# A change to a kernel

A Trainium2 kernel in Tile. Each change is traced through the code before it is run; then its result is given, and at the end why.

## The inputs

From the reference program:

~~~python
kernel_name = 'mk_conv_seq_d1_conv_nchw512_10f044'
def setup_inputs(seed: int = 0):
    np.random.seed(seed)
    _w = jnp.asarray
    def _rec_inputs():
        import jax
        import jax.numpy as jnp
        _gk = jax.random.key(seed)
        x = 7.22e-05 + 1 * jax.random.normal(jax.random.fold_in(_gk, 1), (16, 512, 32, 32), jnp.float32)
        return x
    x = _rec_inputs()
    def _L0_conv_setup():
        import jax, jax.numpy as jnp
        import numpy as np
        NUM_HEADS = 4
        NUM_GROUPS = 8
        EPS = 1e-05
        key = jax.random.key(seed)
        ks = jax.random.split(key, 4)
        b, c, h, w = (16, 512, 32, 32)
        x = jax.random.normal(ks[0], (b, c, h, w), dtype=jnp.float32)
        norm_gamma = jnp.ones((c,), dtype=jnp.float32)
        norm_beta = jnp.zeros((c,), dtype=jnp.float32)
        qkv_w = jax.random.normal(ks[1], (3 * c, c), dtype=jnp.float32) * c ** (-0.5)
        qkv_b = jnp.zeros((3 * c,), dtype=jnp.float32)
        proj_w = jax.random.normal(ks[2], (c, c), dtype=jnp.float32) * c ** (-0.5)
        proj_b = jnp.zeros((c,), dtype=jnp.float32)
        return {'x': x, 'norm_gamma': norm_gamma, 'norm_beta': norm_beta, 'qkv_w': qkv_w, 'qkv_b': qkv_b, 'proj_w': proj_w, 'proj_b': proj_b}
    _L0_conv_all = _L0_conv_setup()
    _L0_conv_in = {k: v for k, v in _L0_conv_all.items() if k in ('norm_gamma', 'norm_beta', 'qkv_w', 'qkv_b', 'proj_w', 'proj_b', )}
    del _L0_conv_all
    return {
        "x": x,
        "L0_conv_norm_gamma": _L0_conv_in["norm_gamma"],
        "L0_conv_norm_beta": _L0_conv_in["norm_beta"],
        "L0_conv_qkv_w": _L0_conv_in["qkv_w"],
        "L0_conv_qkv_b": _L0_conv_in["qkv_b"],
        "L0_conv_proj_w": _L0_conv_in["proj_w"],
        "L0_conv_proj_b": _L0_conv_in["proj_b"],
    }
~~~

## The kernel

This version passes the check below. Parts that the changes do not touch are left out, as marked.

~~~python
import heapq
import math
from contextlib import ExitStack, nullcontext
import concourse.bass as bass
import concourse.tile as tile
from concourse import mybir
from concourse.bass import ds, ts
from concourse.masks import make_identity
from concourse._compat import with_exitstack
F32 = mybir.dt.float32
F32R = mybir.dt.float32r
I32 = mybir.dt.int32
AF = mybir.ActivationFunctionType
ALU = mybir.AluOpType
AX = mybir.AxisListType
P = 128
HEADS = 4
GROUPS = 8
EPS = 1e-5
BLK = 32
HALF = 512
C12 = 4096.0
DOWN = 1.0 - 2.0**-13
UP = 1.0 + 1.0 / C12
SEED = -C12 / (C12 + 1.0)
LIMIT = 1e20
def plain(t):
    return t.bitcast(F32)
class Norm:
    def __init__(self, nc, gn, ps, avg, neghalf, gamma, beta, ncc, n, tags=("acc", "acc")):
        self.tags = tags
        self.nc, self.gn, self.ps, self.avg, self.neghalf = nc, gn, ps, avg, neghalf
        self.gamma, self.beta, self.ncc, self.n = gamma, beta, ncc, n
        self.pin = lambda ins: ins
    def chunk(self, mv, x, c):
        for step in self.chunk_steps(mv, x, c):
            step()
    def chunk_steps(self, mv, x, c):
        nc = self.nc
        st = self.gn.tile([P, self.n // HALF, 6], F32, tag="st", name="st")
        def half(h):
            return nc.vector.bn_stats(st[:, h, :], x[:, ts(h, HALF)])
        def whole():
            return nc.vector.bn_aggr(mv[:, c, :], st.rearrange("p h s -> p (h s)"))
        return [lambda h=h: half(h) for h in range(self.n // HALF)] + [whole]
    def group(self, mv, first=0):
        for step in self.group_steps(mv, first):
            step()
        return self.result
    def group_steps(self, mv, first=0, sign=1.0):
        nc, gn, k = self.nc, self.gn, mv.shape[1]
        t = {}
        def tile_(n):
            t[n] = gn.tile([P, k], F32, tag=n, name=n)
            return t[n]
        def bank(n):
            tag = self.tags[n == "pv"]
            t[n] = self.ps.tile([P, HALF], F32, tag=tag, name=n)[:, :k]
            return t[n]
        def scale():
            ins = nc.vector.tensor_mul(tile_("sc"), t["rstd"], self.gamma[:, first : first + k])
            self.result = t["mu"], t["sc"]
            return ins
        return [
            lambda: nc.tensor.matmul(bank("pm"), self.avg, mv[:, :, 0], start=True, stop=True),
            lambda: nc.vector.tensor_sub(tile_("d"), mv[:, :, 0], t["pm"]),
            lambda: nc.vector.tensor_mul(tile_("d2"), t["d"], t["d"]),
            lambda: nc.vector.tensor_add(tile_("vv"), t["d2"], mv[:, :, 1]),
            lambda: nc.vector.tensor_scalar_mul(tile_("mu"), t["pm"], sign),
            lambda: nc.tensor.matmul(bank("pv"), self.avg, t["vv"], start=True, stop=True),
            lambda: nc.vector.tensor_scalar_add(tile_("ve"), t["pv"], EPS),
            lambda: nc.gpsimd.tensor_tensor(
                tile_("rstd"), t["ve"], self.neghalf[:, :k], ALU.pow
            ),
            scale,
        ]
    def shift(self, mu, sc, first=0):
        nc, k = self.nc, mu.shape[1]
        t = self.gn.tile([P, k], F32, tag="t", name="t")
        self.pin(nc.vector.tensor_mul(t, mu, sc))
        sh = self.gn.tile([P, k], F32, tag="sh", name="sh")
        self.pin(nc.vector.tensor_sub(sh, self.beta[:, first : first + k], t))
        return sh
    def apply(self, xn, x, sc, sh, c, on_scalar):
        i = slice(c, c + 1)
        if on_scalar:
            return self.nc.scalar.activation(
                xn, x, AF.Identity, bias=sh[:, i], scale=sc[:, i]
            )
        return self.nc.vector.tensor_scalar(xn, x, sc[:, i], sh[:, i], ALU.mult, ALU.add)
@with_exitstack
def attention_block(
    ctx: ExitStack,
    tc: tile.TileContext,
    x: bass.AP,
# ... lines 96 to 103 left out
):
    nc = tc.nc
    B, C, N = x.shape
    NCC = C // P
    NH2 = N // HALF
    NB = N // P
    GC = C // GROUPS
    SCALE = 1.0 / math.sqrt(C // HEADS)
    assert C // HEADS == P and P % GC == 0 and GC % 32 == 0 and NCC == 4 and NH2 == 2
    dims = (B, C, N, NCC, NH2, NB, GC, SCALE)
    const = ctx.enter_context(tc.tile_pool(name="const", bufs=1))
    avg = const.tile([P, P], F32, name="avg")
    neghalf = const.tile([P, NCC], F32, name="neghalf")
    gamma_sb = const.tile([P, NCC], F32, name="gamma_sb")
    beta_sb = const.tile([P, NCC], F32, name="beta_sb")
    qkb_sb = const.tile([P, 2 * NCC], F32, name="qkb_sb")
    vb_sb = const.tile([P, NCC], F32, name="vb_sb")
    projb_sb = const.tile([P, NCC], F32, name="projb_sb")
    flag = const.tile([1, 1], I32, name="flag")
# ... lines 123 to 126 left out
    redo = nc.values_load(flag[0:1, 0:1], min_val=0, max_val=1,
                          skip_runtime_bounds_check_because="a comparison's result: 0 or 1")
    with tc.If(redo > 0, label="redo"):
        with ExitStack() as general:
            general_path(general, tc, x, sources, out, consts, dims)
class Job:
    def __init__(self, name, needs, first, second, finish, passes, whole=False):
        self.name, self.needs, self.whole = name, needs, whole
        self.first, self.second, self.finish = first, second, finish
        self.behind, self.hold, self.lets_go, self.over, self.held = None, False, False, False, None
        self.cost = 0.857 * passes if whole else 3 * 0.227 * passes
AHEAD = 2
BANKS = 6
LAG = 4
SPLIT = (1,)
NEGATIVE = (0, 2, 3)
UNITS = tuple((2 * j + half + 2, ("w", j, half)) for j in range(8) for half in range(2)), (
    (4, ("w", 0, 0)), (5, ("w", 0, 1)), (6, ("w", 2, 0)), (7, ("w", 2, 1)),
    (8, ("w", 3, 0)), (9, ("w", 3, 1)), (9, ("d", 1, 0)), (9, ("s", 1, 0)),
    (10, ("d", 1, 1)), (10, ("s", 1, 1)),
    (11, ("w", 4, 0)), (12, ("w", 4, 1)), (13, ("h", 1, 0)), (13, ("h", 1, 1)),
    (14, ("w", 5, 0)), (15, ("w", 5, 1)), (16, ("w", 6, 0)), (17, ("w", 6, 1)),
    (18, ("w", 7, 0)), (19, ("w", 7, 1)),
)
ENDS = [{kind_j for _, kind_j in units[:2]} for units in UNITS], [
    {kind_j for _, kind_j in units[-2:]} for units in UNITS]
SUM_COST = 0.857 - len(SPLIT) / 8 * (0.857 - 3 * 0.227)
ORDERS = ((1, 4, 6, 2, 5, 7, 3), (1, 6, 7, 5, 3, 4, 2))
TOGETHER = ((1,), (6,), (7, 5), (3, 4), (2,))
CHAIN = (1, 6, 5, 3)
BEFORE = {p: (-1.0 / UP) ** i for i, p in enumerate(CHAIN)}
AFTER = {p: (-UP) ** i for i, p in enumerate(CHAIN)}
ADDS_TO = {1: ("c11",), 2: ("c11",), 6: ("c21",), 7: ("c21", "c22"), 4: ("c21",), 5: ("c22",),
           3: ("c12",)}
FACTOR_A = {1: "a11", 2: "a12", 3: "s4", 4: "a22", 5: "s1", 6: "s2", 7: "s3"}
FACTOR_B = {1: "b11", 2: "b21", 3: "b22", 4: "t4", 5: "t1", 6: "t2", 7: "t3"}
SUMS_A = (("s1", "+", "a21", "a22"), ("s2", "-", "s1", "a11"), ("s3", "-", "a11", "a21"),
          ("s4", "-", "a12", "s2"))
SUMS_B = {"t1": ("b12", "b11"), "t2": ("b22", "t1"), "t3": ("b22", "b12"), "t4": ("t2", "b21")}
def fast_path(ctx, tc, x, sources, out, consts, flag, dims):
    nc = tc.nc
    B, C, N, NCC, NH2, NB, GC, SCALE = dims
    gamma, beta, qkv_wT, qk_b, v_b, proj_wT, proj_b = sources
    avg, neghalf, gamma_sb, beta_sb, qkb_sb, vb_sb, projb_sb = consts
    DRAM, PSUM = bass.MemoryType.DRAM, bass.MemoryType.PSUM
    KAPPA = SCALE * UP**3
    KC = NCC // 2
    one = ctx.enter_context(tc.tile_pool(name="one", bufs=1))
    big = ctx.enter_context(tc.tile_pool(name="big", bufs=37))
    lpool = ctx.enter_context(tc.tile_pool(name="l", bufs=1))
    vpool = ctx.enter_context(tc.tile_pool(name="v", bufs=NB - len(SPLIT)))
    wpool = ctx.enter_context(tc.tile_pool(name="w", bufs=6))
    ypool = ctx.enter_context(tc.tile_pool(name="y", bufs=5))
    gn = ctx.enter_context(tc.tile_pool(name="gn", bufs=2))
    dpool = ctx.enter_context(tc.tile_pool(name="rows", bufs=4, space=DRAM))
    kept = ctx.enter_context(tc.tile_pool(name="kept", bufs=1, space=DRAM))
    ps = ctx.enter_context(tc.tile_pool(name="ps", bufs=1, space=PSUM))
    ps_o = ctx.enter_context(tc.tile_pool(name="ps_o", bufs=1, space=PSUM))
    banks_in_turn = list(range(BANKS))
    def new_bank(name, hold=False):
        k = banks_in_turn.pop(0)
        if not hold:
            banks_in_turn.append(k)
        return ps.tile([P, HALF], F32, tag=f"acc{k}", name=name), k
    def let_go(k):
        banks_in_turn.append(k)
    latest = {}
    def pin(ins):
        latest[ins.ins.engine] = tc.keep_in_program_order(ins)
        return ins
    act, dve, pool, sp, pe = nc.scalar, nc.vector, nc.gpsimd, nc.sync, nc.tensor
    def whole_tile(name, dtype=F32):
        return big.tile([P, N], dtype, tag="big", name=name)
    def upper(h, a, on_scalar=False):
        if on_scalar:
            pin(act.mul(h, a, DOWN))
        else:
            pin(dve.tensor_scalar_mul(h, a, DOWN))
    done = set()
    def parts(key, a, side, on_scalar=False):
        t = [whole_tile(f"{'_'.join(map(str, key))}_{i}", F32R) for i in range(3)]
        return t, part_steps(t, a, side, on_scalar, key)
# ... lines 209 to 211 left out
        def last():
            pin(dve.scalar_tensor_tensor(r, sf, -C12, hf, ALU.mult, ALU.add))
            done.add(key)
# ... lines 215 to 226 left out
    for key in ([("qk", p, g) for p in ORDERS[0] for g in range(2)]
                + [(k, i) for k in ("v", "proj") for i in range(NCC)]):
        n = "kept_" + "_".join(map(str, key))
        kept_w[key] = kept.tile([P, 3 * HALF], F32, tag=n, name=n)
    def new_w(b, key):
        t = wpool.tile([P, 3 * HALF], F32R, tag="w", name=f"w_{b}_{'_'.join(map(str, key))}")
        wt[b, key] = [t[:, ts(i, HALF)] for i in range(3)]
        return plain(t)
    def load_w(b, key):
        pin(sp.dma_start(new_w(b, key), kept_w[key]))
        done.add(("w", b, key))
    def load_raw(key, t, eng=None):
        site, m = key
        raw_w[key] = t
        if site == "v":
            pin((eng or sp).dma_start(t, qkv_wT[ts(m, P), 2 * C : 3 * C]))
        else:
            pin((eng or sp).dma_start(
                t.rearrange("p (c n) -> p c n", c=NCC),
                proj_wT.rearrange("(c p) n -> p c n", p=P)[:, :, ts(m, P)],
            ))
        done.add(("raw", key))
    def load_factors(g, eng=None):
        src = qkv_wT.rearrange("(c p) n -> p c n", p=P)
        t = [whole_tile(f"blocks_{g}_{i}") for i in range(4)]
        for i, name in enumerate(("a11", "a12", "a21", "a22", "s1", "s2", "s3", "s4")):
            raw_w[name, g] = t[i // 2][:, ts(i % 2, HALF)]
            if i < 4:
                for w in range(2):
                    m = w * HEADS + 2 * g + i // 2
                    pin((eng or sp).dma_start(
                        raw_w[name, g][:, ts(w, KC * P)].rearrange("p (c n) -> p c n", c=KC),
                        src[:, ds(KC * (i % 2), KC), ts(m, P)],
                    ))
    def factor_sums(g):
        def sum_(to, sign, i, j):
            f = dve.tensor_add if sign == "+" else dve.tensor_sub
            pin(f(raw_w[to, g], raw_w[i, g], raw_w[j, g]))
        def scale(p):
            t = raw_w[FACTOR_A[p], g]
            pin(act.mul(t, t, BEFORE[p]))
        return ([lambda s=s: sum_(*s) for s in SUMS_A]
                + [lambda p=p: scale(p) for p in CHAIN[1:]])
    def make_w(b, key, on_scalar=True):
        full_w[b, key] = new_w(b, key)
        source = (FACTOR_A[key[1]], key[2]) if key[0] == "qk" else key
        return part_steps(wt[b, key], lambda: raw_w[source], "w", on_scalar, ("w", b, key))
    def keep_w(b, key):
        pin(pool.dma_start(kept_w[key], full_w.pop((b, key))))
    begun, in_chain = set(), {}
    raw_b, part_b, qkr, qp, kp, vs, os_, op = {}, {}, {}, {}, {}, {}, {}, {}
    def qk_job(b, p, pair):
        g, w = divmod(pair, 2)
        key, name = ("qk", p, g), FACTOR_B[p]
        def a(k, c):
            return wt[b, key][k][:, ts(w * KC + c, P)]
        def moving(k, c):
            return part_b[b, name][k][:, ts(c, HALF)]
        def first():
            return [(a(1, c), moving(2, c)) for c in range(KC)]
        def second():
            return [(a(k, c), moving(k // 2, c)) for c in range(KC) for k in (0, 2)]
        def finish(bank):
            if (b, w, 2 * g) not in qkr:
                for h in (2 * g, 2 * g + 1):
                    qkr[b, w, h] = whole_tile(f"qk_{b}_{w}_{h}")
            scale = AFTER.get(p, -1.0 if p == 4 else 1.0)
            for name in ADDS_TO[p]:
                row, half = int(name[1]) - 1, int(name[2]) - 1
                c = qkr[b, w, 2 * g + row][:, ts(half, HALF)]
                m = w * HEADS + 2 * g + row
                if (b, pair, name) not in begun:
                    begun.add((b, pair, name))
                    pin(act.activation(c, bank, AF.Identity, bias=qkb2[:, m : m + 1],
                                       scale=scale))
                elif abs(scale) == 1.0:
                    (pin(dve.tensor_add(c, c, bank)) if scale > 0 else
                     pin(dve.tensor_sub(c, c, bank)))
                else:
                    pin(dve.scalar_tensor_tensor(c, bank, scale, c, ALU.mult, ALU.add))
            done.add(("qk", b, p, pair))
        job = Job(("qk", b, p, pair), [("w", b, key), ("xp", b, name)], first, second, finish, KC)
        i = CHAIN.index(p) if p in CHAIN else -1
        if i >= 0:
            job.hold, job.lets_go = True, i == len(CHAIN) - 1
            job.behind = in_chain.get((b, pair))
            in_chain[b, pair] = job
        return job
    def whole_qk_job(b, w, h, half):
        m = w * HEADS + h
        def second():
            return [(raw_w[f"a{h % 2 + 1}{c // KC + 1}", h // 2][:, ts(w * KC + c % KC, P)],
                     x_of(b, c, half)) for c in range(NCC)]
        def finish(bank):
            if half == 0:
                qkr[b, w, h] = whole_tile(f"qk_{b}_{w}_{h}")
            pin(act.activation(qkr[b, w, h][:, ts(half, HALF)], bank, AF.Identity,
                               bias=qkb2[:, m : m + 1], scale=1.0 / UP))
            done.add(("qkw", b, w, h, half))
        return Job(("qkw", b, w, h, half), [("xn", b, c, half) for c in range(NCC)], None, second,
                   finish, NCC, True)
    again = {}
    def load_again(b, m, half):
        t = again[b, m, half] = ypool.tile([P, HALF], F32, tag="y", name=f"y_{b}_{m}_{half}")
        pin(pool.dma_start(t, x[b, ts(m, P), ts(half, HALF)]))
    def proj_job(b, m, half):
        i = ts(half, HALF)
        key = ("proj", m)
        def w(k, c):
            return wt[b + 1, key][k][:, ts(c, P)]
        def first():
            return [(w(1, c), op[b, c][2][:, i]) for c in range(NCC)]
        def second():
            return [(w(k, c), op[b, c][k // 2][:, i]) for c in range(NCC) for k in (0, 2)]
        def finish(bank):
            assert ("pb", m) in done
            t = again.pop((b, m, half))
            pin(dve.scalar_tensor_tensor(t, bank, pb2[:, m : m + 1], t, ALU.add, ALU.add))
            pin((sp if b == B - 1 else pool).dma_start(out[b, ts(m, P), i], t))
        return Job(("proj", b, m, half), [("w", b + 1, key)] + [("op", b, c) for c in range(NCC)],
                   first, second, finish, NCC)
    def v_job(b, j):
        whole = b == 0
        def w(k, c):
            return wt[b, ("v", c)][k]
        def block(c):
            return f"b{c // KC + 1}{j // (NB // 2) + 1}"
        i = lambda c: ds(c % KC * HALF + j % (NB // 2) * P, P)
        def first():
            return [(part_b[b, block(c)][2][:, i(c)], w(1, c)) for c in range(NCC)]
        def second():
            if whole:
                return [(raw_b[b, block(c)][:, i(c)], raw_w["v", c]) for c in range(NCC)]
            return [(part_b[b, block(c)][k // 2][:, i(c)], w(k, c))
                    for c in range(NCC) for k in (0, 2)]
        def finish(bank):
            if whole:
                vs[b, j] = (vpool.tile([P, C], F32, tag="vp00" if j in SPLIT else "v",
                                       bufs=1 if j in SPLIT else None, name=f"v_{b}_{j}"))
                pin(act.copy(vs[b, j], bank))
            elif j in SPLIT:
                vp[b, j] = [vpool.tile([P, C], F32R, tag=f"vp{SPLIT.index(j)}{i}", bufs=1,
                                       name=f"vp_{b}_{j}_{i}") for i in range(3)]
                vs[b, j] = whole_tile(f"v_{b}_{j}")[:, :C]
                pin(act.mul(vs[b, j], bank, UP))
                z = start["v", b, NB - 1] - 4
                spread(z, z + 6, part_steps(vp[b, j], lambda: vs[b, j], "w", True, ("vp", b, j)))
            else:
                vs[b, j] = vpool.tile([P, C], F32, tag="v", name=f"v_{b}_{j}")
                pin(act.mul(vs[b, j], bank, -UP if j in NEGATIVE else 1.0))
        half = j // (NB // 2)
        needs = [("xn", b, c, half) for c in range(NCC)] if whole else [
            k for c in range(NCC) for k in (("w", b, ("v", c)), ("xp", b, block(c)))]
        return Job(("v", b, j), needs, first, second, finish, NCC, whole)
    pt, tot, po, ep, vp = {}, {}, {}, {}, {}
    def score_job(b, h, j, half):
        i = ts(half, HALF)
        def finish(bank):
            if half == 0:
                pt[b, h, j] = whole_tile(f"p_{b}_{h}_{j}")
            pin(act.activation(pt[b, h, j][:, i], bank, AF.Exp, scale=KAPPA))
        def first():
            return [(kp[b, h][1][:, ts(j, P)], qp[b, h][2][:, i])]
        def second():
            return [(kp[b, h][k][:, ts(j, P)], qp[b, h][k // 2][:, i]) for k in (0, 2)]
        return Job(("att", b, h, j, half), [("qp", b, h), ("kp", b, h)], first, second, finish, 1)
    def split_exponentials(b, h, j):
        ep[b, h, j], steps = parts(("ep", b, h, j), lambda: pt[b, h, j], "x", True)
        return steps
    def sum_up(b, h, kind, j, half):
        i = ts(half, HALF)
        unit = b, h, kind, j, half
        first, last = (unit[2:] in ends[b > 0] for ends in ENDS)
        if first:
            po[half] = ps_o.tile([P, HALF], F32, tag=f"o{half}", name=f"po_{b}_{h}_{half}")
        def add(w, m, stop=False):
            pin(pe.matmul(po[half], w, m, start=first, stop=stop, skip_group_check=True))
        if kind == "w":
            add(vs[b, j][:, ts(h, P)], pt[b, h, j][:, i], last)
        elif kind == "s":
            pin(act.mul(po[half], po[half], SEED))
        else:
            assert {("ep", b, h, j), ("vp", b, j)} <= done, unit
            for k in (1,) if kind == "d" else (0, 2):
                add(vp[b, j][k][:, ts(h, P)], ep[b, h, j][2 if k == 1 else k // 2][:, i])
        if last:
            if half == 0:
                os_[b, h] = whole_tile(f"o_{b}_{h}")
            pin(act.copy(os_[b, h][:, i], po[half]))
            done.add(("o", b, h, half))
    def running_sum(b, h, j):
        if j == 0:
            return
        t = pt[b, h, j]
        if j == 1:
            tot[b, h] = whole_tile(f"tot_{b}_{h}")
            pin(dve.tensor_add(tot[b, h], pt[b, h, 0], t))
        else:
            pin(dve.tensor_add(tot[b, h], tot[b, h], t))
        if j == NB - 1 and (b, h) != (B - 1, HEADS - 1):
            denominators(b, h)
    spans = one.tile([BLK, B * HEADS], F32, name="spans")
    rinv = {}
    def sums_over_keys(b, h):
        turned = whole_tile(f"tt_{b}_{h}")
        pin(dve.transpose(turned, tot.pop((b, h))))
        part = lpool.tile([P, N // BLK], F32, tag="part", name=f"part_{b}_{h}")
        pin(dve.tensor_reduce(part, turned.rearrange("p (c m) -> p c m", m=BLK), AX.X, ALU.add))
        l = lpool.tile([BLK, 4, BLK], F32, tag="l", name=f"l_{b}_{h}")
        pin(dve.tensor_add(l[:, 0, :], part[ts(0, BLK), :], part[ts(1, BLK), :]))
        pin(dve.tensor_add(l[:, 1, :], part[ts(2, BLK), :], part[ts(3, BLK), :]))
        pin(dve.tensor_add(l[:, 2, :], l[:, 0, :], l[:, 1, :]))
        return l
    def span(b, h, l, r):
        worst = lpool.tile([BLK, BLK], F32, tag="worst", name=f"worst_{b}_{h}")
        i = b * HEADS + h
        pin(dve.scalar_tensor_tensor(
            worst, l, 1.0, r, ALU.mult, ALU.max, accum_out=spans[:, i : i + 1]
        ))
    def denominators(b, h):
        l = sums_over_keys(b, h)
        pin(dve.transpose(l[:, 3, :], l[:, 2, :]))
        r = lpool.tile([BLK, BLK], F32, tag="r", bufs=2, name=f"r_{b}_{h}")
        pin(dve.reciprocal(r, l[:, 3, :]))
        row = dpool.tile([1, N], F32, tag="row", name=f"row_{b}_{h}")
        pin(pool.dma_start(row.rearrange("o (c i) -> (o c) i", i=BLK), r))
        span(b, h, l[:, 3, :], r)
        rinv[b, h] = whole_tile(f"rinv_{b}_{h}")
        pin(pool.dma_start(rinv[b, h], row.to_broadcast((P, N))))
    def divide(b, h):
        o = os_[b, h]
        assert {("o", b, h, 0), ("o", b, h, 1)} <= done
        pin(dve.scalar_tensor_tensor(o, o, UP**2 if b else UP, rinv.pop((b, h)), ALU.mult, ALU.mult))
        done.add(("o", b, h))
    norm = {}
    def x_of(b, c, half):
        return raw_b[b, f"b{c // KC + 1}{half + 1}"][:, ts(c % KC, HALF)]
    def load_x(b, c, half, eng=None):
        name = f"b{c // KC + 1}{half + 1}"
        if (b, name) not in raw_b:
            raw_b[b, name] = whole_tile(f"x_{b}_{name}")
        pin((eng or pool).dma_start(x_of(b, c, half), x[b, ts(c, P), ts(half, HALF)]))
    def chunk_steps(b, c):
        if c == 0:
            norm[b] = gn.tile([P, NCC, 2], F32, tag="mv", name=f"mv_{b}")
        mv = norm[b]
        st = gn.tile([P, NH2, 6], F32, tag="st", name=f"st_{b}_{c}")
        def half(i):
            pin(dve.bn_stats(st[:, i, :], x_of(b, c, i)))
        def both():
            pin(dve.bn_aggr(mv[:, c, :], st.rearrange("p h s -> p (h s)")))
        return [lambda i=i: half(i) for i in range(NH2)] + [both]
    def group_steps(b, k=None):
        k = k or slice(0, NCC)
        n = k.stop - k.start
        t = {}
        def small(name):
            t[name] = gn.tile([P, n], F32, tag=f"{name}{n}", name=f"{name}_{b}_{k.start}")
            return t[name]
        def bank(name, columns):
            a = new_bank(f"{name}_{b}_{k.start}")[0][:, :n]
            t[name] = a
            pin(pe.matmul(a, avg, columns, start=True, stop=True))
        def about():
            mv = norm[b]
            pin(dve.tensor_sub(small("d"), mv[:, k, 0], t["pm"]))
            pin(dve.tensor_mul(small("d2"), t["d"], t["d"]))
            pin(dve.tensor_add(small("vv"), t["d2"], mv[:, k, 1]))
            pin(dve.tensor_copy(small("mu"), t["pm"]))
        def root():
            pin(dve.tensor_scalar_add(small("ve"), t["pv"], EPS))
            pin(pool.tensor_tensor(small("rstd"), t["ve"], neghalf[:, :n], ALU.pow))
        def scale():
            pin(dve.tensor_mul(small("sc"), t["rstd"], gamma_sb[:, k]))
            pin(dve.tensor_mul(small("t"), t["mu"], t["sc"]))
            pin(dve.tensor_sub(small("sh"), beta_sb[:, k], t["t"]))
            for c in range(n):
                norm[b, k.start + c] = t["sc"][:, c : c + 1], t["sh"][:, c : c + 1]
        return [
            lambda: bank("pm", norm[b][:, k, 0]), about, lambda: bank("pv", t["vv"]), root, scale,
        ]
    def normalise(b, c, half, on_scalar=False):
        sc, sh = norm[b, c]
        t = x_of(b, c, half)
        if on_scalar:
            pin(act.activation(t, t, AF.Identity, bias=sh, scale=sc))
        else:
            pin(dve.tensor_scalar(t, t, sc, sh, ALU.mult, ALU.add))
        done.add(("xn", b, c, half))
    def x_sum(b, name):
        i, j = (raw_b[b, k] for k in SUMS_B[name])
        raw_b[b, name] = whole_tile(f"x_{b}_{name}")
        pin(dve.tensor_sub(raw_b[b, name], i, j))
    def x_parts(b, name, on_scalar=False):
        if name[0] == "b":
            row, half = int(name[1]) - 1, int(name[2]) - 1
            assert all(("xn", b, KC * row + c, half) in done for c in range(KC))
        part_b[b, name], steps = parts(("xp", b, name), lambda: raw_b[b, name], "x", on_scalar)
        return steps
    def qk_parts(b, h, on_scalar=False):
        if b == 0 and h < 2:
            assert all(("qkw", b, w, h, i) in done for w in range(2) for i in range(NH2)), (b, h)
        else:
            pairs = [h // 2 * 2 + w for w in range(2)]
            assert all(("qk", b, p, pair) in done for p in ORDERS[b > 0] for pair in pairs), (b, h)
        qp[b, h], first = parts(("qp", b, h), lambda: qkr[b, 0, h], "x", on_scalar)
        kp[b, h], second = parts(("kp", b, h), lambda: qkr[b, 1, h], "w", on_scalar)
        return [s for two in zip(first, second) for s in two]
    def o_parts(b, h, on_scalar=False):
        assert ("o", b, h) in done
        op[b, h], steps = parts(("op", b, h), lambda: os_[b, h], "x", on_scalar)
        return steps
    names = []
    for b in range(B):
        names += [("v", b, j) for j in range(NB)]
        if b == 0:
            names += [("qkw", b, w, h, half)
                      for h in range(2) for w in range(2) for half in range(NH2)]
        if b == 0:
            names += [("qk", b, p, pair) for p in ORDERS[0] for pair in (2, 3)]
        else:
            names += [("qk", b, p, pair) for ps_ in TOGETHER for pair in range(NCC) for p in ps_]
        if b:
            names += [("proj", b - 1, m, half) for m in range(NCC) for half in range(NH2)]
        names += [("att", b, h, j, half)
                  for h in range(HEADS) for j in range(NB) for half in range(NH2)]
    make = {"v": v_job, "qkw": whole_qk_job, "qk": qk_job, "proj": proj_job, "att": score_job}
    jobs = [make[n[0]](*n[1:]) for n in names]
    begins, now = [], 0.0
    for job in jobs:
        begins.append(now)
        now += job.cost + (SUM_COST if job.name[0] == "att" else 0.0)
    begins.append(now)
    start = dict(zip(names, begins))
    needed = {n: begins[max(0, i - AHEAD)] for i, n in enumerate(names)}
    tasks, count = [], [0]
    def at(time, step):
        count[0] += 1
        heapq.heappush(tasks, (time, count[0], step))
    def spread(a, z, steps):
        for i, s in enumerate(steps):
            at(a + (z - a) * i / len(steps), s)
    def lazily(make_steps, n, *args):
        held = []
        def step(i):
            if i == 0:
                held.extend(make_steps(*args))
                assert len(held) == n, (len(held), n)
            held[i]()
        return [lambda i=i: step(i) for i in range(n)]
    def run_tasks(until):
        while tasks and tasks[0][0] <= until:
            heapq.heappop(tasks)[2]()
    def head(b, h):
        if h < HEADS:
            return start["att", b, h, 0, 0]
        return start["v", b + 1, 0] if b + 1 < B else begins[-1]
    FETCH = 9.0
    for n in names:
        kind, b, *rest = n
        due = needed[n] - FETCH
        if kind == "v" and b and rest[0] == 0:
            for c in range(NCC):
                if b == 1:
                    at(due - 30 + 5 * c, lambda c=c: load_raw(("v", c), whole_tile(f"rv_{c}")[:, :HALF]))
                    spread(due - 20 + 5 * c, due - 16 + 5 * c, lazily(make_w, 3, 1, ("v", c)))
                    at(due - 14 + 5 * c, lambda c=c: keep_w(1, ("v", c)))
                else:
                    at(due, lambda b=b, c=c: load_w(b, ("v", c)))
        elif kind == "qk" and b and rest[1] in (0, 2):
            at(due, lambda b=b, p=rest[0], g=rest[1] // 2: load_w(b, ("qk", p, g)))
        elif kind == "proj" and rest[1] == 0:
            key = ("proj", rest[0])
            if b == 0:
                at(due - 14, lambda key=key: load_raw(key, whole_tile(f"rp_{key[1]}")[:, :HALF]))
                at(due - 1, lambda m=rest[0]: projection_bias(m))
                spread(due, due + 2, lazily(make_w, 3, 1, key))
                at(due + 5, lambda key=key: keep_w(1, key))
            else:
                at(due, lambda b=b, key=key: load_w(b + 1, key))
    at(-60, lambda: [load_raw(("v", c), ypool.tile([P, HALF], F32, tag="y", name=f"rv0_{c}"))
                     for c in range(NCC)])
    at(-50, lambda: load_factors(0))
    at(-45, lambda: load_factors(1))
    first_qk = start["qk", 0, ORDERS[0][0], 2]
    need_sum = {4: ("t1", "t2", "t4"), 7: ("t3",)}
    steps, late = [], []
    for i, p in enumerate(ORDERS[0]):
        to = steps if i < 5 else late
        to += [lambda n=n: x_sum(0, n) for n in need_sum.get(p, ())]
        if i == 1:
            to += factor_sums(1)
        to += lazily(x_parts, 3, 0, FACTOR_B[p], True)
        to += lazily(make_w, 3, 0, ("qk", p, 1))
        to.append(lambda p=p: keep_w(0, ("qk", p, 1)))
    spread(-2.0, -1.0, steps[:14])
    spread(11.0, 46.0, steps[14:])
    spread(first_qk - 3, first_qk + 5, late)
    steps = factor_sums(0)
    for i, p in enumerate(ORDERS[0]):
        steps += lazily(make_w, 3, 0, ("qk", p, 0))
        steps.append(lambda p=p: keep_w(0, ("qk", p, 0)))
    spread(22.0, 48.0, steps[:16])
    spread(start["att", 0, 0, 0, 0] + 8, start["att", 0, 3, 0, 0] + 12, steps[16:])
    last_x = {}
    def last_loads():
        t = raw_w["last"] = whole_tile("last_w")[:, :C]
        pin(sp.dma_start(t, proj_wT[ts(HEADS - 1, P), :]))
        for m in range(NCC):
            last_x[m] = whole_tile(f"last_x_{m}")
            pin(pool.dma_start(last_x[m], x[B - 1, ts(m, P), :]))
    for b in range(B):
        if b:
            t0, t1, t2, t3 = (head(b - 1, h) for h in range(HEADS))
            for c in range(NCC):
                for half in range(NH2):
                    at(t0 + 2 + c, lambda c=c, b=b, half=half: load_x(b, c, half))
                u = t0 + 4 * (b == 1) + 3 * c
                spread(u + 12, u + 15, lazily(chunk_steps, 3, b, c))
            u = t1 + 6 * (b == 1)
            for later, s in zip((6, 7, 15, 16, 19), lazily(group_steps, 5, b)):
                at(u + later, s)
            spread(u + 21, u + 27, [lambda b=b, c=c, half=half: normalise(b, c, half)
                                      for c in range(NCC) for half in range(NH2)])
            spread(t2 + 8, t3 + 18, [
                s for n in ("b11", "b21", "b12", "b22") for s in lazily(x_parts, 3, b, n, True)
            ])
            a = head(b - 1, HEADS)
            steps = []
            for n in (("t1", "t2"), ("t3",)):
                steps += [lambda b=b, n=i: x_sum(b, n) for i in n]
                steps += lazily(x_parts, 3, b, n[-1], True)
            spread(a - 4, a + 13, steps + lazily(x_parts, 3, b, "t1", True))
            z = start["qk", b, 7, 0]
            spread(z, z + 6, [lambda b=b: x_sum(b, "t4")] + lazily(x_parts, 3, b, "t4", True))
        if b == 0:
            z = start["qk", b, ORDERS[0][0], 2]
            spread(z + 1, z + 9, lazily(qk_parts, 6, b, 0, True))
            z = start["att", b, 0, 0, 0]
            spread(z + 3, z + 14, lazily(qk_parts, 6, b, 1, True))
        else:
            z = start["qk", b, ORDERS[1][-1], 3] + 3
            spread(z, z + 8, lazily(qk_parts, 6, b, 0, True))
            spread(z + 8, z + 16, lazily(qk_parts, 6, b, 1, True))
        for h in range(2, HEADS):
            spread(head(b, h - 2) + 10, head(b, h - 1) + 4, lazily(qk_parts, 6, b, h, b == 0))
        for h in range(HEADS):
            at(head(b, h + 1) + 12, lambda b=b, h=h: divide(b, h))
        if b == B - 1:
            a = head(b, HEADS - 1)
            for h in range(HEADS - 1):
                spread(a + 2 + 4 * h if h < 2 else a + 13, a + 5 + 4 * h if h < 2 else a + 17,
                       lazily(o_parts, 3, b, h, True))
            at(a - 30, last_loads)
            for m in range(NCC):
                at(a, lambda m=m: load_w(B, ("proj", m)))
        else:
            a = start["qk", b + 1, ORDERS[1][1], 2]
            z = start["proj", b, 0, 0] - 4
            for h in range(HEADS):
                u = a + (z - a) * h / HEADS
                spread(u, u + (z - a) / HEADS, lazily(o_parts, 3, b, h, True))
            for m in range(NCC):
                for half in range(NH2):
                    at(start["proj", b, m, half] - 7,
                       lambda b=b, m=m, half=half: load_again(b, m, half))
    pb2 = one.tile([P, NCC], F32, name="pb2")
    def projection_bias(m):
        a = new_bank(f"pb_{m}")[0][:, :1]
        for c in range(NCC):
            pin(pe.matmul(a, raw_w["proj", m][:, ts(c, P)], vb_sb[:, c : c + 1],
                          start=(c == 0), stop=(c == NCC - 1)))
        pin(dve.tensor_add(pb2[:, m : m + 1], a, projb_sb[:, m : m + 1]))
        done.add(("pb", m))
    qkb2 = one.tile([P, 2 * NCC], F32, name="qkb2")
    def qk_biases():
        pin(dve.tensor_scalar_mul(qkb2, qkb_sb, 1.0 / UP))
    at(3.0, qk_biases)
    primer = one.tile([BLK, 1], F32, name="primer")
    ones = one.tile([BLK, 1], F32, name="ones")
    pin(pool.memset(ones, 1.0))
    for c in range(NCC):
        for half in range(NH2):
            load_x(0, c, half, (sp, act)[half])
    for t, src in ((gamma_sb, gamma), (beta_sb, beta), (qkb_sb, qk_b), (vb_sb, v_b),
                   (projb_sb, proj_b)):
        pin(pool.dma_start(t, src))
    pin(act.activation(primer, ones, AF.Exp))
    pin(dve.memset(avg, 0.0))
    for g in range(P // GC):
        pin(dve.memset(avg[ts(g, GC), ts(g, GC)], 1.0 / GC))
    pin(dve.memset(neghalf, -0.5))
    run_tasks(-5.0)
    first_v = jobs[: NB // 2]
    for job in first_v:
        job.bank = new_bank(f"first_{job.name[2]}")[0]
    stats = [chunk_steps(0, c) for c in range(NCC)]
    groups = [group_steps(0, slice(c, c + 1)) for c in range(NCC)]
    def values(c, some):
        for job in some:
            w, m = job.second()[c]
            pin(pe.matmul(job.bank, w, m, start=(c == 0), stop=(c == NCC - 1)))
    def warm(n):
        for _ in range(n):
            pin(pe.matmul(idle, avg, avg, start=True, stop=True))
    idle = ps_o.tile([P, HALF], F32, tag="o0", name="idle")[:, :P]
    warm(14)
    for s in stats[0]:
        s()
    nothing = lambda: None
    for c in range(NCC):
        more = stats[c + 1] if c + 1 < NCC else [nothing] * 3
        steps, early = groups[c], max(0, c - 2)
        if c < 2:
            fill = [lambda: warm(3 * c), lambda: warm(2 + 5 * c)]
        else:
            fill = [lambda j=j: values(c - 2, first_v[j : j + 1]) for j in range(2)]
        fill[0]()
        steps[0]()
        more[0]()
        steps[1]()
        fill[1]()
        more[1]()
        steps[2]()
        steps[3]()
        more[2]()
        steps[4]()
        for half in range(NH2):
            normalise(0, c, half, True)
        if c >= 2:
            values(c - 2, first_v[2:])
    values(NCC - 2, first_v)
    values(NCC - 1, first_v)
    run_tasks(-1.0)
    for job in first_v:
        job.finish(job.bank)
    def ready(job):
        missing = [k for k in job.needs if k not in done]
        assert not missing, (job.name, missing)
    def emit_first(job):
        name = "acc_" + "_".join(map(str, job.name))
        if job.behind:
            job.bank, job.held = job.behind.bank, job.behind.held
        else:
            job.bank, job.held = new_bank(name, job.hold)
        if job.whole:
            return
        ready(job)
        products = job.first()
        for i, (w, m) in enumerate(products):
            pin(pe.matmul(job.bank, w, m, start=(i == 0 and not job.behind),
                          stop=(i == len(products) - 1), skip_group_check=True))
        pin(act.mul(job.bank, job.bank, SEED))
    def emit_second(job):
        ready(job)
        products = job.second()
        for i, (w, m) in enumerate(products):
            pin(pe.matmul(job.bank, w, m, start=(job.whole and i == 0),
                          stop=(i == len(products) - 1), skip_group_check=True))
        job.finish(job.bank)
        job.over = True
        if job.lets_go:
            let_go(job.held)
    waiting, summing = [], []
    def catch_up(n):
        while waiting and waiting[0][0] <= n:
            sum_up(*waiting.pop(0)[1])
        while summing and summing[0][0] <= n:
            b, h, j = summing.pop(0)[1]
            if b and j in SPLIT:
                for step in split_exponentials(b, h, j):
                    step()
            running_sum(b, h, j)
    emitted = len(first_v)
    run_tasks(begins[emitted])
    for n, job in enumerate(jobs):
        if n < len(first_v):
            continue
        kind = job.name[0]
        ahead = 1 if kind in ("v", "proj") else AHEAD
        while (emitted < len(jobs) and emitted <= n + ahead
               and (jobs[emitted].behind is None or jobs[emitted].behind.over)):
            emit_first(jobs[emitted])
            emitted += 1
        emit_second(job)
        catch_up(n if kind == "att" else n + LAG)
        if kind == "att":
            b, h, j, half = job.name[1:]
            if (j, half) == (0, 0):
# ... lines 816 to 821 left out
    last_w = raw_w["last"]
    catch_up(len(jobs) + LAG)
    h = HEADS - 1
    l = sums_over_keys(b, h)
    every = lpool.tile([P, BLK], F32, tag="part", name="every")
# ... lines 827 to 829 left out
    inv = whole_tile("rinv_last")
    for half in range(NH2):
        i, k = ts(half, HALF), HALF // BLK
        pin(dve.transpose(
# ... lines 834 to 837 left out
    span(b, h, l[:, 2, :], every[:BLK])
    total = lpool.tile([BLK, BLK], F32, tag="total", name="total")
    row = lpool.tile([BLK, BLK], F32, tag="total_row", name="total_row")
    all_ = gn.tile([1, 1], F32, tag="fine", name="fine")
    pin(dve.memset(total, 0.0))
    pin(dve.tensor_reduce(total[:, :1], spans, AX.X, ALU.add))
    pin(dve.transpose(row, total))
    pin(dve.tensor_reduce(all_, row[:1], AX.X, ALU.add))
    pin(dve.tensor_scalar(flag, all_, LIMIT, 0.0, ALU.is_le, ALU.is_equal))
    outputs = [(m, half) for half in range(NH2) for m in range(NCC)]
    banks = {}
    def last_first(m, half):
        n, name = len(banks), f"last_{m}_{half}"
        a = banks[m, half] = (new_bank(name)[0] if n < BANKS else
                              ps_o.tile([P, HALF], F32, tag=f"o{n - BANKS}", name=name))
        for c in range(h):
            pin(pe.matmul(a, wt[B, ("proj", m)][1][:, ts(c, P)],
                          op[b, c][2][:, ts(half, HALF)], start=(c == 0), stop=(c == h - 1),
                          skip_group_check=True))
        pin(act.mul(a, a, SEED))
    def last_second(m, half):
        for c in range(h):
            for k in (0, 2):
                pin(pe.matmul(banks[m, half], wt[B, ("proj", m)][k][:, ts(c, P)],
                              op[b, c][k // 2][:, ts(half, HALF)], start=False, stop=False,
                              skip_group_check=True))
    last_first(*outputs[0])
    for i, (m, half) in enumerate(outputs):
        if i + 1 < len(outputs):
            last_first(*outputs[i + 1])
        last_second(m, half)
    for i, (m, half) in enumerate(outputs):
        a, k = banks[m, half], ts(half, HALF)
        pin(pe.matmul(a, last_w[:, ts(m, P)], os_[b, h][:, k], start=False, stop=True,
                      skip_group_check=True))
# ... lines 873 to 878 left out
def general_path(ctx, tc, x, sources, out, consts, dims):
    nc = tc.nc
    B, C, N, NCC, NH2, NB, GC, SCALE = dims
    qkv_wT, proj_wT = sources[2], sources[5]
    avg, neghalf, gamma_sb, beta_sb, qkb_sb, vb_sb, projb_sb = consts
    pool = ctx.enter_context(tc.tile_pool(name="g_one", bufs=1))
    work = ctx.enter_context(tc.tile_pool(name="g_two", bufs=2))
    rows = ctx.enter_context(tc.tile_pool(name="g_rows", bufs=NB))
    ps_s = ctx.enter_context(tc.tile_pool(name="g_ps_s", bufs=1, space=bass.MemoryType.PSUM))
    ps_t = ctx.enter_context(tc.tile_pool(name="g_ps_t", bufs=2, space=bass.MemoryType.PSUM))
    ps_a = ctx.enter_context(tc.tile_pool(name="g_ps_a", bufs=2, space=bass.MemoryType.PSUM))
    ident = pool.tile([P, P], F32, name="ident")
    make_identity(nc, ident)
    wqkv = [pool.tile([P, 3 * C], F32, name=f"gw_{c}") for c in range(NCC)]
    wproj = [pool.tile([P, C], F32, name=f"gwp_{c}") for c in range(NCC)]
# ... lines 894 to 897 left out
    def product(lhs, rhs):
        acc = ps_a.tile([P, HALF], F32, tag="acc", name="g_acc")
        for c in range(NCC):
            nc.tensor.matmul(acc, lhs(c), rhs(c), start=(c == 0), stop=(c == NCC - 1))
        return acc
    with tc.For_i(0, B, 1) as b:
        xs = [pool.tile([P, N], F32, name=f"gx_{c}") for c in range(NCC)]
        xn = [pool.tile([P, N], F32, name=f"gxn_{c}") for c in range(NCC)]
        vs = [pool.tile([P, C], F32, name=f"gv_{j}") for j in range(NB)]
        q = [pool.tile([P, N], F32, name=f"gq_{w}") for w in range(2)]
        o = [pool.tile([P, N], F32, name=f"go_{h}") for h in range(HEADS)]
        mv = work.tile([P, NCC, 2], F32, tag="mv", name="g_mv")
# ... lines 910 to 919 left out
        for h in range(HEADS):
            for w in range(2):
                i = w * HEADS + h
                for half in range(NH2):
                    acc = product(
                        lambda c: wqkv[c][:, ts(i, P)], lambda c: xn[c][:, ts(half, HALF)]
# ... lines 926 to 929 left out
            l = work.tile([P, NB], F32, tag="l", name="g_l")
            ps = []
            for pair in range(NB // 2):
                s = ps_s.tile([P, 2, N], F32, tag="s", name="g_s")
                for i in range(2):
                    for half in range(NH2):
                        nc.tensor.matmul(
                            s[:, i, ts(half, HALF)], q[0][:, ts(2 * pair + i, P)],
                            q[1][:, ts(half, HALF)], start=True, stop=True,
                        )
                nmax = work.tile([P, 2], F32, tag="nmax", name="g_nmax")
                nc.vector.tensor_reduce(nmax, s, AX.X, ALU.max, negate=True)
                nc.scalar.mul(nmax, nmax, SCALE)
                for i in range(2):
                    p = rows.tile([P, N], F32, tag="p", name="g_p")
                    nc.scalar.activation(
                        p, s[:, i, :], AF.Exp, bias=nmax[:, i : i + 1], scale=SCALE,
                        accum_out=l[:, 2 * pair + i : 2 * pair + i + 1],
                    )
                    ps.append(p)
            rinv = work.tile([P, NB], F32, tag="rinv", name="g_rinv")
            nc.vector.reciprocal(rinv, l)
            for qb, p in enumerate(ps):
                nc.scalar.activation(p, p, AF.Identity, scale=rinv[:, qb : qb + 1])
                pT = work.tile([P, NB, P], F32, tag="pT", name="g_pT")
                for g in range(NB // 4):
                    t = ps_t.tile([P, 4, P], F32, tag="t", name="g_t")
# ... lines 957 to 959 left out
                acc = ps_a.tile([P, HALF], F32, tag="acc", name="g_po")
# ... lines 961 to 968 left out
        for i in range(NCC):
            for half in range(NH2):
                acc = product(lambda c: wproj[c][:, ts(i, P)], lambda c: o[c][:, ts(half, HALF)])
                y = work.tile([P, HALF], F32, tag="y", name="g_y")
# ... lines 973 to 977 left out
def kernel(**inputs):
# ... lines 979 to 981 left out
    def a(name):
        return np.asarray(inputs[name])
    def columns(v):
        return np.ascontiguousarray(v.reshape(-1, 128).T)
# ... lines 986 to 1001 left out
    args = [
        nc.dram_tensor(f"in_{n}", v.shape, mybir.dt.from_np(v.dtype), kind="ExternalInput").ap()
        for n, v in arrays.items()
    ]
    args.append(nc.dram_tensor("out_y", (b, c, h * w), F32, kind="ExternalOutput").ap())
# ... lines 1007 to 1011 left out
~~~

## The check

Each version is built for the chip and then run in the instruction-level simulator with its race detector on. The run must end, and the outputs must be finite and agree with the reference within bounds. A version can fail by a data race, a semaphore race, a deadlock, NaN or inf, wrong values, a read of memory that it has not written, or a refusal by the build. The simulator fills memory that was never written with NaN and refuses most reads of bytes that still belong to an earlier tile. Tile gives a tile its slot at its first write; tiles of one tag take their slots in the order in which the code first writes them, while other ready work may be reordered; a deadlock over slots is found when the kernel is built. The race detector takes semaphore waits and drains, with what follows from them, as order. Queue order serves between TensorE's matmuls and transposes, except in the row-tile case below; on another engine it does not order a compute instruction's write after an earlier compute instruction's read, whatever the distance. It also counts as data races, when nothing orders them, two engines on one PSUM bank and 32-partition quadrant, reads included; two matmuls from different row tiles of one tiling mode into one bank and quadrant; and two Pool instructions in which different Q7 cores both read or both write the same 16 partitions, the cores being counted from each operand's start partition. A wait on an engine's compute instruction covers its earlier compute instructions. Most reads of SBUF or PSUM bytes last written under another tensor's name are refused, padding included.

## Change 1, to the kernel above

~~~diff
--- before.py
+++ after.py
@@ -136,7 +136,7 @@
         self.behind, self.hold, self.lets_go, self.over, self.held = None, False, False, False, None
         self.cost = 0.857 * passes if whole else 3 * 0.227 * passes
 AHEAD = 2
-BANKS = 6
+BANKS = 8
 LAG = 4
 SPLIT = (1,)
 NEGATIVE = (0, 2, 3)
@@ -151,8 +151,8 @@
 ENDS = [{kind_j for _, kind_j in units[:2]} for units in UNITS], [
     {kind_j for _, kind_j in units[-2:]} for units in UNITS]
 SUM_COST = 0.857 - len(SPLIT) / 8 * (0.857 - 3 * 0.227)
-ORDERS = ((1, 4, 6, 2, 5, 7, 3), (1, 6, 7, 5, 3, 4, 2))
-TOGETHER = ((1,), (6,), (7, 5), (3, 4), (2,))
+ORDERS = ((1, 4, 6, 2, 5, 7, 3), (1, 6, 7, 5, 4, 3, 2))
+TOGETHER = ((1,), (6, 7), (5, 4), (3, 2))
 CHAIN = (1, 6, 5, 3)
 BEFORE = {p: (-1.0 / UP) ** i for i, p in enumerate(CHAIN)}
 AFTER = {p: (-UP) ** i for i, p in enumerate(CHAIN)}
@@ -181,7 +181,6 @@
     dpool = ctx.enter_context(tc.tile_pool(name="rows", bufs=4, space=DRAM))
     kept = ctx.enter_context(tc.tile_pool(name="kept", bufs=1, space=DRAM))
     ps = ctx.enter_context(tc.tile_pool(name="ps", bufs=1, space=PSUM))
-    ps_o = ctx.enter_context(tc.tile_pool(name="ps_o", bufs=1, space=PSUM))
     banks_in_turn = list(range(BANKS))
     def new_bank(name, hold=False):
         k = banks_in_turn.pop(0)
@@ -378,7 +377,7 @@
         needs = [("xn", b, c, half) for c in range(NCC)] if whole else [
             k for c in range(NCC) for k in (("w", b, ("v", c)), ("xp", b, block(c)))]
         return Job(("v", b, j), needs, first, second, finish, NCC, whole)
-    pt, tot, po, ep, vp = {}, {}, {}, {}, {}
+    pt, tot, po, bank_of, ep, vp = {}, {}, {}, {}, {}, {}
     def score_job(b, h, j, half):
         i = ts(half, HALF)
         def finish(bank):
@@ -398,7 +397,7 @@
         unit = b, h, kind, j, half
         first, last = (unit[2:] in ends[b > 0] for ends in ENDS)
         if first:
-            po[half] = ps_o.tile([P, HALF], F32, tag=f"o{half}", name=f"po_{b}_{h}_{half}")
+            po[half], bank_of[half] = new_bank(f"po_{b}_{h}_{half}", True)
         def add(w, m, stop=False):
             pin(pe.matmul(po[half], w, m, start=first, stop=stop, skip_group_check=True))
         if kind == "w":
@@ -413,6 +412,7 @@
             if half == 0:
                 os_[b, h] = whole_tile(f"o_{b}_{h}")
             pin(act.copy(os_[b, h][:, i], po[half]))
+            let_go(bank_of[half])
             done.add(("o", b, h, half))
     def running_sum(b, h, j):
         if j == 0:
@@ -540,10 +540,13 @@
     for b in range(B):
         names += [("v", b, j) for j in range(NB)]
         if b == 0:
-            names += [("qkw", b, w, h, half)
-                      for h in range(2) for w in range(2) for half in range(NH2)]
-        if b == 0:
-            names += [("qk", b, p, pair) for p in ORDERS[0] for pair in (2, 3)]
+            whole = [("qkw", b, w, h, half)
+                     for h in range(2) for w in range(2) for half in range(NH2)]
+            split = [("qk", b, p, pair) for p in ORDERS[0] for pair in (2, 3)]
+            names += whole[:4]
+            for i in range(4):
+                names += [whole[4 + i], split[i]]
+            names += split[4:]
         else:
             names += [("qk", b, p, pair) for ps_ in TOGETHER for pair in range(NCC) for p in ps_]
         if b:
@@ -729,7 +732,7 @@
     def warm(n):
         for _ in range(n):
             pin(pe.matmul(idle, avg, avg, start=True, stop=True))
-    idle = ps_o.tile([P, HALF], F32, tag="o0", name="idle")[:, :P]
+    idle = new_bank("idle")[0][:, :P]
     warm(14)
     for s in stats[0]:
         s()
@@ -847,9 +850,8 @@
     outputs = [(m, half) for half in range(NH2) for m in range(NCC)]
     banks = {}
     def last_first(m, half):
-        n, name = len(banks), f"last_{m}_{half}"
-        a = banks[m, half] = (new_bank(name)[0] if n < BANKS else
-                              ps_o.tile([P, HALF], F32, tag=f"o{n - BANKS}", name=name))
+        name = f"last_{m}_{half}"
+        a = banks[m, half] = new_bank(name)[0]
         for c in range(h):
             pin(pe.matmul(a, wt[B, ("proj", m)][1][:, ts(c, P)],
                           op[b, c][2][:, ts(half, HALF)], start=(c == 0), stop=(c == h - 1),
~~~

### Trace

1. Hunks in order.
 - `BANKS` goes from 6 to 8, giving tags `acc0`..`acc7`.
 - `ORDERS[1]` and `TOGETHER` reorder the seven products for b ≥ 1.
 - Pool `ps_o` goes.
 - `bank_of` is added; `sum_up` takes `po[half]` from `new_bank(..., True)` and calls `let_go` after the copy.
 - `names` for b = 0 interleaves the last four `qkw` jobs with the first four `qk` jobs, which alters `begins`, `start` and `first_qk`.
 - `idle` and the last outputs use `new_bank`.

2. PSUM space. Eight tags of [128, 512] fp32 are 8 × 2 KiB = 16 KiB per partition, exactly the eight banks the Trainium skill gives. Before it was six `acc` plus `o0`, `o1`, so the total is the same. `general_path` opens its pools after `fast_path`; how the lines between (left out) close the fast pools is unprinted, but the total is unchanged.

3. Can the held banks run out? For b ≥ 1, product 1 of four pairs holds four banks until product 3 calls `let_go`. The two `po` banks are held by attention. A head has 16 jobs; the last unit is at offset 19. After attention, a `v` job calls `catch_up(n + LAG)` with LAG 4, so the first `v` job after the head reaches offset 20, which covers 19, and both `po` banks return before any `qk` job. At most four held leaves four rotating. The list never empties on this count.

4. Does the new order for b ≥ 1 break the chain? Per pair it is 1, 6, 7, 5, 4, 3, 2, so chain members 1, 6, 5, 3 stay in `CHAIN` order. Product 6 of pair 0 is four jobs after product 1 of pair 0, so `behind.over` holds. `TOGETHER` flattens to every product once. The first contribution to each block of C is still product 1 for c11, 6 for c21, 7 for c22 and 3 for c12. The bias is thus added once, through `begun`. The values close.

5. `idle` and the last outputs. `idle` takes a bank in rotation and is used by `warm` only; a later tile on its tag waits for its release. The eight last outputs take eight banks, one each, once all chains have let go. Nothing is found there.

6. The times of b = 0. A whole job costs 0.857 × 4 = 3.428, a split job 3 × 0.227 × 2 = 1.362.
 - Eight `v`: 0 to 27.42. `whole[:4]`: to 41.14.
 - `whole[4]` 41.14; (1,2) 44.57; `whole[5]` 45.93; (1,3) 49.36; `whole[6]` 50.72; (4,2) 54.15; `whole[7]` 55.51; (4,3) 58.94; (6,2) 60.30; attention at 73.92.
 
 `first_qk` was 54.85 and is now 44.57, so `spread(first_qk - 3, first_qk + 5, late)` moves from 51.85..59.85 to 41.57..49.57. The spreads `11.0, 46.0` and `22.0, 48.0` are fixed.

7. Are needs met in time? `steps` has 7 + 17 + 7 + 7 + 7 = 45 entries; the last 31 are 1.129 apart from 11. Product 4 is ready near 20, 6 near 28, 2 near 36, 5 near 44, and 7 and 3 before 49. All precede their jobs, so `ready` does not fire for them.

8. Slots of `wpool`, `bufs=6`, tag "w". `make_w` calls `new_w` at its step 0, and the default `on_scalar=True` selects `act.mul` in `upper`. `part_steps` is partly left out; the printed `upper` and tail are consistent with that. First writes by task time (g1 has jobs in b = 0; g0 is only made and kept):
 - g1 p1 before -1; g1 p4 17.8; g1 p6 25.7; g0 p1 33.4; g1 p2 33.6; g0 p4 39.9; g1 p5 41.5.
 - g1 p7: late index 4, 41.57 + 4 × 0.533 = 43.7.
 - g0 p6: index 15 of `steps[:16]` (7 + 4 + 4 come first), 46.4.
 - g1 p3: late index 11, 47.4.

 g0 p1 and g0 p4 are freed by `keep_w` at 38.3 and 44.8. g0 p6 has only its first step in this spread. The rest, `keep_w` included, is in `steps[16:]` from attention + 8 = 81.9, so it keeps its slot past all of this.

9. Does g1 p3 get a slot? At 46.4 p1, p4, p6, p2, p5, p7 fill six slots, and g0 p6 needs p1 freed by the second products of (1,3). At 47.4 p3 finds p4, p6, p2, p5, p7 and g0 p6 in the six slots. The earliest that can free is p4, after jobs (4,2) and (4,3).

10. What precedes p3's write on ScalarE? The exact `run_tasks` call inside the loop is left out. With tasks run up to the next job's begin, those of 46.4 and 47.4 run after `whole[5]` (next begin 49.36). `emit_first` has then reached n + 2: (1,3) and `whole[6]`. The seed of (1,3) is ahead, so g0 p6 gets p1's slot. The seeds `pin(act.mul(job.bank, job.bank, SEED))` of (4,2) and (4,3) are emitted later and stand behind p3's blocked write on the same pinned engine. The second products of those jobs need the seeds, p4 needs those products, and p3 needs p4's slot: a cycle. If tasks lag by one more job, the seed of (4,2) is ahead, but (4,3) is two jobs further, so p4 still cannot be freed.

11. Does the same count condemn the passing code? Old p7 at 53.98 came after `whole[7]`, with both seeds of product 1 emitted, and took p1's slot. Old p3 at 57.72 came after (4,2), with the seed of (4,3) already emitted, and took p4's slot. It closes there, for p7 with no slack; the late spread moves ten units earlier, the jobs (4,2) and (4,3) by less.

12. Weighing. PSUM banks, chain order and outputs close. The "w" slots do not: seven live tiles on six slots with the freeing matmuls behind the blocked ScalarE write. First writes of one tag keep code order and `pin` keeps engine order, so no reordering escapes. The forecast is a slot deadlock, found when the kernel is built; the unseen `run_tasks` line is the main doubt.

Verdict before the run: it deadlocks (chance of passing: 7 in 100).

### Result

The version deadlocked.

~~~text
DeadlockException: Deadlock detected!
Tile pm_0_3_301 (needed by I-302, InstMatmult from kernel.py::489) is waiting for a slot of tag 'acc3' of pool 'ps' (bufs=1); all of that tag's slots are held by first_3_179.
If the tiles on a line above must be live at the same time, raise bufs= for their tag or give some of them another tag.
  line 1009, in kernel: with tile.TileContext(nc) as tc:
~~~

## Trying a fix

The message: `pm_0_3` waits for `acc3`, held by `first_3`. The four `first_v` tiles name tags 0 to 3 but stay in the rotation until `job.finish`. With `BANKS = 8`, `idle` takes 4, `pm_0_0` to `pm_0_1` take 5 to 7, `pv_0_1` 0, `pm_0_2` 1, `pv_0_2` 2 and `pm_0_3` 3. `first_3` is written at the end of c = 2, before `pm_0_3`, and released only by its finish, behind c = 3. With six banks the last two fell on 4 and 5. `BANKS` and `idle` set it off. The repair must keep those banks out of rotation until finished; dropping only `idle`'s turn would send `pm_0_2` to `acc0`. Steps 8 to 10 found a further slot fault that this one hides, in tag "w"; the late spread must follow product 4's jobs.

~~~diff
--- before.py
+++ after.py
@@ -625,5 +625,5 @@
     spread(-2.0, -1.0, steps[:14])
     spread(11.0, 46.0, steps[14:])
-    spread(first_qk - 3, first_qk + 5, late)
+    spread(first_qk + 10, first_qk + 18, late)
     steps = factor_sums(0)
     for i, p in enumerate(ORDERS[0]):
@@ -723,5 +723,5 @@
     first_v = jobs[: NB // 2]
     for job in first_v:
-        job.bank = new_bank(f"first_{job.name[2]}")[0]
+        job.bank, job.held = new_bank(f"first_{job.name[2]}", True)
     stats = [chunk_steps(0, c) for c in range(NCC)]
     groups = [group_steps(0, slice(c, c + 1)) for c in range(NCC)]
@@ -764,4 +764,5 @@
     for job in first_v:
         job.finish(job.bank)
+        let_go(job.held)
     def ready(job):
         missing = [k for k in job.needs if k not in done]
~~~

Tags 4 to 7 now serve `idle` and the eight statistics tiles, each reused after its last emitted use; all eight banks return before the main loop. The late spread starts at 54.57, so product 7 writes near 56.7, after both jobs of product 1, and product 3 near 60.4, after (4,3); both precede their readiness checks at 65.75 and 68.47. The main risk is the 37 "big" slots, counted below the limit, and the left-out loop lines. Chance of passing: 74 in 100.

The patched version passed the check.

The run confirms that holding the four banks cures the build's deadlock; it was not run on a chip. "must keep those banks out of rotation": false, one more `new_bank` turn after `idle` would put `pm_0_3` on `acc4`. "the late spread must follow": false, delaying g0 p6 leaves p3 p1's slot. That fault was a guess at left-out lines; its hunk, untested alone, gives up the earlier spread.

## Why change 1 failed

The rule comes from the message and the check's description: a tag with `bufs=1` has one slot, taken at the first write and kept until the last use. Earlier wraps escaped because `pv_0_1`, `pm_0_2` and `pv_0_2` are each written and last used before the `first_` tile on their tag. Before the change, six banks and `idle` in `ps_o` put the last two group tiles on tags that no `first_` tile used.

On a chip. The build stops while the instructions are being ordered, so no program exists and nothing reaches a chip.

The trace in hindsight. The forecast of a deadlock was right, but by a wrong cause: the "w" slots were blamed, while the build stopped over a PSUM tag. Step 5 handled `idle` without running the rotation through `first_v` and the groups, so its "Nothing is found there" is false.

Step 12 is false in "PSUM banks, chain order and outputs close": the banks do not.

The time and index counts of steps 6, 8 and 11 recount correctly to within 0.1. The "w" cycle of steps 9 and 10 leaned on the left-out `run_tasks` line and `part_steps`. The patched version moved the late spread together with the bank repair, so its pass does not settle whether that cycle was real.

To carry over. When a change alters the length of a rotating bank list or adds or drops a user of it, number every allocation in code order from the start and check each wrap against tiles already written and still live, above all those whose last use depends on the wrapping tile.
